# A change to a kernel

A Trainium2 kernel in Tile for eight cores. Each change is traced through the code before it is run; then its result is given, and at the end why.

## The inputs

From the reference program:

~~~python
kernel_name = 'mk_prb_d1_jaxref_r8_7519e2'
~~~

The reference program's inputs, by name, type and shape, before any split over the cores:

~~~text
L0_attn_x: bfloat16 [4, 1024, 128]
L0_attn_rby: bfloat16 [3]
L0_attn_Wq: bfloat16 [128, 128]
L0_attn_bq: bfloat16 [128]
L0_attn_Wk: bfloat16 [128, 128]
L0_attn_bk: bfloat16 [128]
L0_attn_Wv: bfloat16 [128, 128]
L0_attn_bv: bfloat16 [128]
L0_attn_Wo: bfloat16 [128, 128]
L0_attn_bo: bfloat16 [128]
L0_attn_ln_gamma: bfloat16 [128]
L0_attn_ln_beta: bfloat16 [128]
L0_ffn_gate_w: bfloat16 [128, 8]
L0_ffn_gate_b: bfloat16 [8]
L0_ffn_w1: bfloat16 [8, 128, 512]
L0_ffn_b1: bfloat16 [8, 512]
L0_ffn_w2: bfloat16 [8, 512, 128]
L0_ffn_b2: bfloat16 [8, 128]
~~~

## The kernel

This version passes the check below. Lines that stand in the diff are not repeated here, as marked.

~~~python
import math
from contextlib import ExitStack
import ml_dtypes
import numpy as np
import concourse.bass as bass
from concourse import mybir
from concourse.kernels.custom_comms.mesh import tile_mesh_allgather_device
F32 = mybir.dt.float32
BF16 = mybir.dt.bfloat16
I32 = mybir.dt.int32
U32 = mybir.dt.uint32
ALU = mybir.AluOpType
ACT = mybir.ActivationFunctionType
AX = mybir.AxisListType
EG = mybir.EngineType
SHIFT = 35.0
MEAN_LIMIT = 30.0
SPREAD_LIMIT = 85.0
EPS = 1e-5
# ... lines 20 to 25 stand in the diff
    nc = tc.nc
    out = outs[0]
    v, s, g, pe_, sy = nc.vector, nc.scalar, nc.gpsimd, nc.tensor, nc.sync
    x = ins["L0_attn_x"]
    with ExitStack() as ctx:
        P1 = ctx.enter_context(tc.sbuf_pool(name="p1", bufs=1))
        WK = ctx.enter_context(tc.sbuf_pool(name="wk", bufs=2))
        PT = ctx.enter_context(tc.sbuf_pool(name="pt", bufs=4))
        HT = ctx.enter_context(tc.sbuf_pool(name="ht", bufs=3))
        SL = ctx.enter_context(tc.sbuf_pool(name="slow", bufs=1))
        psS = ctx.enter_context(tc.psum_pool(name="psS", bufs=2))
        psA = ctx.enter_context(tc.psum_pool(name="psA", bufs=1))
        psF = ctx.enter_context(tc.psum_pool(name="psF", bufs=3))
        def sb(shape, dt, name):
            return P1.tile(shape, dt, name=name)
        def fbank(shape=(128, 512), dt=F32):
            return psF.tile(list(shape), dt, name="f", tag="f")
        p_idx = np.arange(128)
        cst = np.zeros((128, 10), dtype=np.float32)
        cst[:, 0] = 10000.0 ** (-2.0 * (2 * (p_idx // 2)) / 128.0) / (2.0 * math.pi)
        cst[:, 1] = 768.0 + 0.25 * (p_idx % 2)
        for i in range(8):
            cst[:, 2 + i] = ((p_idx // 8) % 8 == i)
        mats = np.concatenate([np.eye(128), (p_idx[:, None] // 8 == p_idx[None, :] // 8)], axis=1).astype(ml_dtypes.bfloat16)
        cst_d, mats_d = nc.inline_tensor(cst, name="cst"), nc.inline_tensor(mats, name="mats")
        own = nc.partition_id() % 2
        oth = 1 - own
        xt = sb([128, 2, 4, 128], BF16, "xt")
        xtf = xt[:].rearrange("p h j d -> p (h j d)")
        rby = sb([128, 3], BF16, "rby")
        ct = sb([128, 10], F32, "ct")
        cm = sb([128, 2, 128], BF16, "cm")
        wall = sb([128, 4, 128], BF16, "wall")
        colb = sb([128, 4], BF16, "colb")
        w1 = sb([128, 8, 512], BF16, "w1")
        w2 = sb([128, 8, 4, 128], BF16, "w2")
        b1 = sb([128, 8, 4], BF16, "b1")
        gw = sb([128, 8], BF16, "gw")
        gbias = sb([128, 8], BF16, "gbias")
        gb = sb([128, 2, 128], BF16, "gb")
        b2 = sb([128, 128], BF16, "b2")
        pos = sb([128, 512], F32, "pos")
        V = sb([128, 8, 16, 9], BF16, "V")
        ones = sb([128, 128], BF16, "ones")
        io8 = sb([128, 8], F32, "io8")
        mpad = sb([128, 4, 128], BF16, "mpad")
        sc = sb([128, 8], F32, "sc")
        warm = sb([128, 2], F32, "warm")
        u = sb([128, 2, 512], F32, "u")
        ph = sb([128, 2, 512], I32, "ph")
        offs = sb([128, 2], F32, "offs")
        peT = sb([128, 1024], BF16, "peT")
        xn = sb([128, 2, 4, 128], BF16, "xn")
        rstd = sb([128, 8], F32, "rstd")
        nmr = sb([128, 8], F32, "nmr")
        mv = sb([128, 8, 2], F32, "mv")
        wT = sb([128, 4, 128], BF16, "wT")
        cols = sb([128, 4], F32, "cols")
        sbq = sb([128, 1], F32, "sbq")
        sm0 = sb([128, 1], F32, "sm0")
        hT = sb([128, 1024], BF16, "hT")
        KT = sb([128, 1024], BF16, "KT")
        QT = sb([128, 512], BF16, "QT")
        QP = sb([128, 8, 512], BF16, "QP")
        xnTo = sb([128, 512], BF16, "xnTo")
        hbT = sb([128, 512], BF16, "hbT")
        acc = sb([128, 4, 128], F32, "acc")
        mask = sb([128, 4, 8], F32, "mask")
        maskT = sb([128, 512], BF16, "maskT")
        flagi = sb([128, 1], I32, "flagi")
        O = sb([128, 4, 128], BF16, "O")
        gam = sb([128, 128], F32, "gam")
        idb, bd = cm[:, 0], cm[:, 1]
        hm = ct[:, 2:10]
        def rsqrt_ops(dst, var, eps, n, tag):
            a = WK.tile([128, n], F32, name=tag + "a", tag=tag + "a")
            na = WK.tile([128, n], F32, name=tag + "n", tag=tag + "n")
            y = WK.tile([128, n], F32, name=tag + "y", tag=tag + "y")
            t = WK.tile([128, n], F32, name=tag + "t", tag=tag + "t")
            ops = [
                lambda: v.tensor_scalar(a[:], var, eps, None, op0=ALU.add),
                lambda: v.tensor_scalar(na[:], var, eps, -0.5, op0=ALU.add, op1=ALU.mult),
                lambda: v.tensor_scalar(t[:].bitcast(I32), a[:].bitcast(I32), 1, None, op0=ALU.logical_shift_right),
                lambda: v.tensor_scalar(y[:].bitcast(I32), t[:].bitcast(I32), -1.0, float(MAGIC), op0=ALU.mult, op1=ALU.add),
            ]
            for it in range(2):
                ops += [
                    lambda: v.tensor_tensor(t[:], y[:], y[:], op=ALU.mult),
                    lambda: v.tensor_tensor(t[:], t[:], na[:], op=ALU.mult),
                    lambda d=(dst if it == 1 else y[:]): v.scalar_tensor_tensor(d, t[:], 1.5, y[:], op0=ALU.add, op1=ALU.mult),
                ]
            return ops
# ... lines 118 to 229 stand in the diff
            groups += [(ci, i, kb, per) for i in range(8) for kb in range(0, 8, per)]
        NG = len(groups)
        ps_of, pt_of = {}, {}
        def scores(n):
            ci, i, kb, per = groups[n]
            j0, nj = CHUNKS[ci]
            t = ps_of.get(n)
            if t is None:
                t = psS.tile([128, 2, 512], F32, name="sg")
            for k in range(per):
                for hi in range(2):
                    r = slice(hi * 64, hi * 64 + 64)
                    pe_.matmul(t[:, hi, k * nj * 128:(k + 1) * nj * 128], KT[r, (kb + k) * 128:(kb + k + 1) * 128],
# ... lines 243 to 282 stand in the diff
            v.tensor_scalar(kb[:], kb[:], 1.0 / 1024.0, None, op0=ALU.mult)
            dk = sb([128, 1024], BF16, "dk")
            v.tensor_scalar(dk[:], KT[:], kb[:], None, op0=ALU.subtract)
            v.tensor_tensor(dk[:], dk[:], dk[:], op=ALU.mult)
            qq = sb([128, 512], BF16, "qq")
            v.tensor_tensor(qq[:], QT[:], QT[:], op=ALU.mult)
            qk = sb([128, 512], BF16, "qk")
            v.tensor_scalar(qk[:], QT[:], kb[:], None, op0=ALU.mult)
            mx = sb([128, 4], F32, "mx")
            yield
            for i, src in enumerate([dk[:, 0:512], dk[:, 512:1024], qq[:], qk[:]]):
                f = fbank()
                pe_.matmul(f[:], bd, src, start=True, stop=True)
                v.tensor_reduce(out=mx[:, i:i + 1], in_=f[:], op=ALU.max, axis=AX.X, apply_absolute_value=(i == 3))
                yield
            v.tensor_tensor(mx[:, 0:1], mx[:, 0:1], mx[:, 1:2], op=ALU.max)
            v.tensor_tensor(mx[:, 0:1], mx[:, 0:1], mx[:, 2:3], op=ALU.mult)
            v.tensor_scalar(mx[:, 0:1], mx[:, 0:1], SPREAD_LIMIT * SPREAD_LIMIT, None, op0=ALU.is_le)
            v.tensor_scalar(mx[:, 3:4], mx[:, 3:4], MEAN_LIMIT, None, op0=ALU.is_le)
            fl = sb([128, 1], BF16, "fl")
            v.tensor_tensor(fl[:], mx[:, 0:1], mx[:, 3:4], op=ALU.mult)
            f = fbank()
            pe_.matmul(f[:, 0:1], ones[:], fl[:], start=True, stop=True)
            v.tensor_copy(flagi[:], f[:, 0:1])
            yield
        def ffn():
            v.tensor_scalar(hbT[:], hT[:, 0:512], cols[:, 3:4], None, op0=ALU.add)
            v.tensor_scalar(sc[:, 3:4], rby[:, 2:3], 0.1 * math.sin(2.0 * math.pi * 0.5), 1.0, op0=ALU.mult, op1=ALU.add)
            v.tensor_scalar(sc[:, 4:5], rby[:, 1:2], 0.1 * EPS, EPS, op0=ALU.mult, op1=ALU.add)
            v.tensor_scalar(sc[:, 5:6], rby[:, 0:1], 0.1, 1.0, op0=ALU.mult, op1=ALU.add)
            v.scalar_tensor_tensor(sc[:, 5:6], rby[:, 2:3], 0.05, sc[:, 5:6], op0=ALU.mult, op1=ALU.add)
            v.tensor_scalar(gam[:], gb[:, 0], sc[:, 5:6], None, op0=ALU.mult)
            v.tensor_tensor(acc[:], xtf[:, bass.ds(own * 512, 512)].rearrange("p (j d) -> p j d", j=4), gb[:, 1:2, :].to_broadcast([128, 4, 128]), op=ALU.add)
            yield
            lg = sb([128, 4, 8], F32, "lg")
            f = fbank()
            for j in range(4):
                pe_.matmul(f[:, j * 8:j * 8 + 8], xnTo[:, j * 128:(j + 1) * 128], gw[:], start=True, stop=True)
            v.tensor_tensor(lg[:], f[:, 0:32].rearrange("p (j e) -> p j e", e=8),
                            gbias[:].unsqueeze(1).to_broadcast([128, 4, 8]), op=ALU.add)
            for j in range(4):
                m8 = WK.tile([128, 8], F32, name="m8")
                i8 = WK.tile([128, 8], U32, name="i8")
                f8 = WK.tile([128, 2], F32, name="f8")
                mk = WK.tile([128, 8], F32, name="mk")
                v.max(m8[:], lg[:, j])
                v.max_index(i8[:], m8[:], lg[:, j])
                v.tensor_copy(f8[:], i8[:, 0:2])
# ... lines 331 to 366 stand in the diff
            s.activation(pt[:, :, 0:w], ps_of[n][:, :, 0:w], ACT.Exp, bias=-SHIFT)
            pt_of[n] = pt
        avs = [None]
        rden = sb([128, 2, 2, 4], F32, "rden")
        def pv(n):
            pt = pt_of[n]
            ci, i, kb, per = groups[n]
            j0, nj = CHUNKS[ci]
            if kb == 0 and i % 2 == 0:
                avs[0] = psA.tile([128, 2, 2, 4, 9], F32, name="av")
            av = avs[0]
            for k in range(per):
                for hi in range(2):
                    for j in range(nj):
                        c = k * nj * 128 + j * 128
                        pe_.matmul(av[:, i % 2, hi, j], pt[:, hi, c:c + 128], V[:, kb + k, hi * 8 + i],
                                   start=(kb + k == 0 and i % 2 == 0 and hi == 0 and j == 0), stop=(kb + k == 7),
                                   skip_group_check=True)
            if kb + per == 8 and i % 2 == 1:
                v.reciprocal(rden[:, :, :, 0:nj], av[:, :, :, 0:nj, 8])
                for hi in range(2):
                    c = hi * 64 + (i - 1) * 8
                    v.tensor_tensor(O[:, j0:j0 + nj, c:c + 16].rearrange("p j (g d) -> p g j d", d=8),
                                    av[:, :, hi, 0:nj, 0:8], rden[:, :, hi, 0:nj].unsqueeze(3).to_broadcast([128, 2, nj, 8]),
                                    op=ALU.mult)
        ov = out.rearrange("b s d -> (b s) d").rearrange("(r p j) d -> p r j d", r=8, p=128, j=4)
        U = sb([128, 4, 128], F32, "U")
        mv2 = sb([128, 4, 2], F32, "mv2")
        rs2 = sb([128, 4], F32, "rs2")
        OT = sb([128, 4, 128], BF16, "OT")
        def project(ci):
            j0, nj = CHUNKS[ci]
            last = ci == len(CHUNKS) - 1
# ... lines 400 to 408 stand in the diff
                v.bn_aggr(mv2[:, j0 + j], st2[:])
            js = slice(j0, j0 + nj)
            if last:
                s.activation(rs2[:, js], mv2[:, js, 1], ACT.Sqrt, bias=sc[:, 4:5])
            for j in range(nj):
                v.scalar_tensor_tensor(U[:, j0 + j], yp[:, j], mv2[:, j0 + j, 0:1], gam[:], op0=ALU.subtract, op1=ALU.mult)
            if last:
                v.reciprocal(rs2[:, js], rs2[:, js])
            else:
                for op in rsqrt_ops(rs2[:, js], mv2[:, js, 1], sc[:, 4:5], nj, "r2"):
                    op()
        def send(ci):
            j0, nj = CHUNKS[ci]
            mine = sb([128, nj, 128], BF16, "mine%d" % ci)
            every = sb([128, 8, nj, 128], BF16, "every%d" % ci)
            for j in range(nj):
                v.scalar_tensor_tensor(mine[:, j], U[:, j0 + j], rs2[:, j0 + j:j0 + j + 1], acc[:, j0 + j],
                                       op0=ALU.mult, op1=ALU.add)
            tile_mesh_allgather_device(tc, every[:].rearrange("p r j d -> p r (j d)"), mine[:].rearrange("p j d -> p (j d)"),
                                       "R p f -> S p R f", replica_groups=[list(range(8))])
            sy.dma_start(out=ov[:, 0:4, j0:j0 + nj], in_=every[:, 0:4])
            s.dma_start(out=ov[:, 4:8, j0:j0 + nj], in_=every[:, 4:8])
        def slow_path():
            Os = SL.tile([128, 4, 128], BF16, name="Os")
            Osf = Os[:].rearrange("p j d -> p (j d)")
            QPf = QP[:].rearrange("p i q -> p (i q)")
            Vf = V[:].rearrange("p k h d -> p k (h d)")
            with tc.For_i(0, 32, 1) as ij:
                i, j = ij // 4, ij % 4
                qs = SL.tile([128, 128], BF16, name="qs")
                v.tensor_copy(qs[:], QPf[:, bass.ds(ij * 128, 128)])
                for hi in range(2):
                    r = slice(hi * 64, hi * 64 + 64)
                    m2 = SL.tile([128, 2], F32, name="m2")
                    m = SL.tile([128, 1], F32, name="m")
                    pr = SL.tile([128, 1024], BF16, name="pr")
                    sps = []
                    for c in range(2):
                        sp = fbank()
                        pe_.matmul(sp[:], qs[r, :], KT[r, c * 512:(c + 1) * 512], start=True, stop=True)
                        v.tensor_reduce(out=m2[:, c:c + 1], in_=sp[:], op=ALU.max, axis=AX.X)
                        sps.append(sp)
                    v.tensor_tensor(m[:], m2[:, 0:1], m2[:, 1:2], op=ALU.max)
                    v.tensor_scalar(m[:], m[:], -1.0, None, op0=ALU.mult)
                    for c in range(2):
                        s.activation(pr[:, c * 512:(c + 1) * 512], sps[c][:], ACT.Exp, bias=m[:])
                    prT = SL.tile([128, 8, 128], BF16, name="prT")
                    for c in range(2):
                        tp = fbank((128, 4, 128), BF16)
                        for k in range(4):
                            pe_.transpose(tp[:, k], pr[:, (4 * c + k) * 128:(4 * c + k + 1) * 128], idb)
                        v.tensor_copy(prT[:, 4 * c:4 * c + 4], tp[:])
                    op = fbank()
                    for k in range(8):
                        pe_.matmul(op[:, 0:9], prT[:, k], Vf[:, k, bass.ds(i * 9 + hi * 72, 9)], start=(k == 0), stop=(k == 7))
                    rr = SL.tile([128, 1], F32, name="rr")
                    v.reciprocal(rr[:], op[:, 8:9])
                    v.tensor_scalar(Osf[:, bass.ds(j * 128 + i * 8 + hi * 64, 8)], op[:, 0:8], rr[:], None, op0=ALU.mult)
            OsT = SL.tile([128, 4, 128], BF16, name="OsT")
            tp = fbank((128, 4, 128), BF16)
            for j in range(4):
                pe_.transpose(tp[:, j], Os[:, j], idb)
            v.tensor_scalar(OsT[:], tp[:], sc[:, 3:4], None, op0=ALU.mult)
            f = fbank()
            pe_.matmul(f[:], wT[:, 3], OsT[:].rearrange("p j q -> p (j q)"), start=True, stop=True)
            v.tensor_tensor(hbT[:], hbT[:], f[:], op=ALU.add)
            v.memset(QP[:], 0.0)
            v.memset(V[:, :, :, 0:8], 0.0)
# ... lines 477 to 494 stand in the diff
                pv(n)
                pv(n + 1)
                if n < GUARD_AT:
                    next(gd, None)
# ... lines 499 to 510 stand in the diff
~~~

## The check

Each version is built for the chip and then run in the instruction-level simulator with its race detector on. The run must end, and the outputs must be finite and agree with the reference within bounds. A version can fail by a data race, a semaphore race, a deadlock, NaN or inf, wrong values, a read of memory that it has not written, or a refusal by the build. The simulator fills memory that was never written with NaN and refuses most reads of bytes that still belong to an earlier tile. Tile gives a tile its slot at its first write; tiles of one tag take their slots in the order in which the code first writes them, while other ready work may be reordered; a deadlock over slots is found when the kernel is built.

## Change 1, to the kernel above

~~~diff
--- before.py
+++ after.py
@@ -20,6 +20,7 @@
 MAGIC = 0x5F3759DF
 CHUNKS = [(0, 3), (3, 1)]
 GUARD_AT = 16
+PROJECT_AT = 70
 def input_shard_spec():
     return {"L0_attn_x": (("core_a", "core_b"), None, None)}
 def kernel(tc, ins, outs):
@@ -118,112 +119,105 @@
         with tc.manual_schedule(engines={EG.PE, EG.Activation, EG.DVE, EG.Pool}):
             xv = x[0].rearrange("(h p j) d -> p h j d", h=2, p=128, j=4)
             with nc.allow_non_contiguous_dma(reason="small bias"):
+                sy.dma_start(out=rby[:], in_=ins["L0_attn_rby"][None, :].to_broadcast([128, 3]))
+                s.dma_start(out=xt[:, 1], in_=xv[:, 1])
                 sy.dma_start(out=xt[:, 0], in_=xv[:, 0])
-                s.dma_start(out=xt[:, 1], in_=xv[:, 1])
-                sy.dma_start(out=rby[:], in_=ins["L0_attn_rby"][None, :].to_broadcast([128, 3]))
                 s.dma_start(out=ct[:], in_=cst_d[:, :])
                 sy.dma_start(out=cm[:].rearrange("p a b -> p (a b)"), in_=mats_d[:, :])
-                for i, n in ((1, "q"), (0, "k")):
+                for i, n in ((1, "q"), (0, "k"), (2, "v"), (3, "o")):
                     sy.dma_start(out=wall[:, i], in_=ins["L0_attn_W" + n][:, :])
-                    sy.dma_start(out=colb[:, 1 - i:2 - i], in_=ins["L0_attn_b" + n][:].unsqueeze(1))
-                for i, n in ((2, "v"), (3, "o")):
-                    sy.dma_start(out=wall[:, i], in_=ins["L0_attn_W" + n][:, :])
-                    sy.dma_start(out=colb[:, i:i + 1], in_=ins["L0_attn_b" + n][:].unsqueeze(1))
+                    k = {"q": 0, "k": 1, "v": 2, "o": 3}[n]
+                    sy.dma_start(out=colb[:, k:k + 1], in_=ins["L0_attn_b" + n][:].unsqueeze(1))
                 for q in range(4):
                     sy.dma_start(out=w1[:, 2 * q:2 * q + 2], in_=ins["L0_ffn_w1"][2 * q:2 * q + 2].rearrange("e h f -> h e f"))
                     sy.dma_start(out=w2[:, 2 * q:2 * q + 2],
                                  in_=ins["L0_ffn_w2"][2 * q:2 * q + 2].rearrange("e (p c) h -> p e c h", c=4))
                 g.iota(pos[:].rearrange("p (j q) -> p j q", j=4), pattern=[[1, 4], [4, 128]], base=0,
                        channel_multiplier=0, allow_small_or_imprecise_dtypes=True)
+                g.dma_start(out=gw[:], in_=ins["L0_ffn_gate_w"][:, :])
+                g.dma_start(out=gbias[:], in_=ins["L0_ffn_gate_b"][None, :].to_broadcast([128, 8]))
+                g.dma_start(out=b1[:], in_=ins["L0_ffn_b1"].rearrange("e (p c) -> p e c", c=4))
+                g.memset(b2[:], 0.0)
+                g.dma_start(out=gb[:, 0], in_=ins["L0_attn_ln_gamma"][None, :].to_broadcast([128, 128]))
+                g.dma_start(out=gb[:, 1], in_=ins["L0_attn_ln_beta"][None, :].to_broadcast([128, 128]))
+                g.dma_start(out=b2[0:8, :], in_=ins["L0_ffn_b2"][:, :])
                 g.memset(V[:, :, :, 8:9], 1.0)
                 pm = 0.1 * math.sin(2.0 * math.pi * 0.25)
                 v.memset(warm[:], 0.0)
                 s.activation(warm[:, 0:1], warm[:, 1:2], ACT.Sin)
-                def stats(dyn, k):
-                    for j in range(4):
-                        st = WK.tile([128, 6], F32, name="st%d" % (k * 4 + j))
-                        yield lambda st=st, j=j: v.bn_stats(st[:], xtf[:, bass.ds(dyn * 512 + j * 128, 128)])
-                        yield lambda st=st, j=j: v.bn_aggr(mv[:, k * 4 + j], st[:])
-                so = list(stats(own, 0))
-                for i in (0, 2, 1, 4, 3, 6, 5, 7):
-                    so[i]()
-                v.tensor_scalar(sc[:, 0:1], rby[:, 2:3], pm, 1.0, op0=ALU.mult, op1=ALU.add)
-                rs_own = rsqrt_ops(rstd[:, 0:4], mv[:, 0:4, 1], EPS, 4, "r10")
-                rs_oth = rsqrt_ops(rstd[:, 4:8], mv[:, 4:8, 1], EPS, 4, "r11")
-                st_o = list(stats(oth, 1))
-                rs_own[0]()
-                v.reciprocal(sc[:, 0:1], sc[:, 0:1])
-                rs_own[1]()
-                rs_own[2]()
-                v.tensor_tensor(sc[:, 0:1], sc[:, 0:1], ct[:, 0:1], op=ALU.mult)
-                rs_own[3]()
-                st_o[0]()
-                v.scalar_tensor_tensor(offs[:, 1:2], sc[:, 0:1], 512.0, ct[:, 1:2], op0=ALU.mult, op1=ALU.add)
-                v.tensor_copy(offs[:, 0:1], ct[:, 1:2])
+                sc_ops = [
+                    lambda: v.tensor_scalar(sc[:, 0:1], rby[:, 2:3], pm, 1.0, op0=ALU.mult, op1=ALU.add),
+                    lambda: v.reciprocal(sc[:, 0:1], sc[:, 0:1]),
+                    lambda: v.tensor_tensor(sc[:, 0:1], sc[:, 0:1], ct[:, 0:1], op=ALU.mult),
+                    lambda: v.scalar_tensor_tensor(offs[:, 1:2], sc[:, 0:1], 512.0, ct[:, 1:2], op0=ALU.mult, op1=ALU.add),
+                    lambda: v.tensor_copy(offs[:, 0:1], ct[:, 1:2]),
+                ]
+                scale_ops = [
+                    lambda: v.tensor_scalar(sc[:, 1:2], rby[:, 0:1], 0.1, 1.0, op0=ALU.mult, op1=ALU.add),
+                    lambda: v.scalar_tensor_tensor(sc[:, 1:2], rby[:, 1:2], 0.05, sc[:, 1:2], op0=ALU.mult, op1=ALU.add),
+                    lambda: v.scalar_tensor_tensor(sc[:, 1:2], rby[:, 2:3], 0.15, sc[:, 1:2], op0=ALU.mult, op1=ALU.add),
+                    lambda: v.tensor_scalar(sc[:, 1:2], sc[:, 1:2], 1.0 / math.sqrt(8.0), None, op0=ALU.mult),
+                    lambda: v.tensor_tensor(sm0[:], hm[:, 0:1], sc[:, 1:2], op=ALU.mult),
+                    lambda: v.tensor_copy(cols[:, 0:2], colb[:, 0:2]),
+                    lambda: v.tensor_tensor(sbq[:], cols[:, 0:1], sc[:, 1:2], op=ALU.mult),
+                ]
+                sts = []
+                for k in range(8):
+                    st = WK.tile([128, 6], F32, name="st%d" % k)
+                    dyn = own if k < 4 else oth
+                    v.bn_stats(st[:], xtf[:, bass.ds(dyn * 512 + (k % 4) * 128, 128)])
+                    sts.append(st)
+                    if k == 0:
+                        sc_ops.pop(0)()
+                    if k >= 1:
+                        v.bn_aggr(mv[:, k - 1], sts[k - 1][:])
+                    if k >= 3 and sc_ops:
+                        sc_ops.pop(0)()
+                v.bn_aggr(mv[:, 7], sts[7][:])
                 s.activation(u[:, 0], pos[:], ACT.Identity, scale=sc[:, 0:1], bias=offs[:, bass.ds(own, 1)])
                 s.activation(u[:, 1], pos[:], ACT.Identity, scale=sc[:, 0:1], bias=offs[:, bass.ds(oth, 1)])
-                rs_own[4]()
-                st_o[2]()
-                rs_own[5]()
-                st_o[1]()
-                rs_own[6]()
-                st_o[4]()
-                rs_own[7]()
-                st_o[3]()
-                st_o[6]()
-                rs_own[8]()
-                v.tensor_scalar(ph[:, 0], u[:, 0].bitcast(I32), 18, 18, op0=ALU.logical_shift_left, op1=ALU.logical_shift_right)
-                rs_own[9]()
-                st_o[5]()
-                st_o[7]()
+                def phase(k):
+                    v.tensor_scalar(ph[:, k], u[:, k].bitcast(I32), 18, 18, op0=ALU.logical_shift_left, op1=ALU.logical_shift_right)
+                    s.activation(peT[:, k * 512:k * 512 + 512], ph[:, k], ACT.Sin, scale=-6.283185 / 16384.0, bias=3.1415925)
+                rs = rsqrt_ops(rstd[:], mv[:, :, 1], EPS, 8, "r1")
+                for k, op in enumerate(rs):
+                    op()
+                    if k == 4:
+                        phase(0)
+                    elif k == 8:
+                        phase(1)
+                    elif k not in (0, len(rs) - 1) and scale_ops:
+                        scale_ops.pop(0)()
+                v.scalar_tensor_tensor(nmr[:, 4:8], mv[:, 4:8, 0], -1.0, rstd[:, 4:8], op0=ALU.mult, op1=ALU.mult)
                 for j in range(4):
                     v.tensor_scalar(xn[:, 0, j], xtf[:, bass.ds(own * 512 + j * 128, 128)], mv[:, j, 0:1], rstd[:, j:j + 1],
                                     op0=ALU.subtract, op1=ALU.mult)
-                v.tensor_scalar(ph[:, 1], u[:, 1].bitcast(I32), 18, 18, op0=ALU.logical_shift_left, op1=ALU.logical_shift_right)
-                wps = fbank((128, 2, 128), BF16)
-                for i in range(2):
-                    pe_.transpose(wps[:, 1 - i], wall[:, 1 - i], idb)
-                s.copy(wT[:, 0:2], wps[:])
-                s.activation(peT[:, 0:512], ph[:, 0], ACT.Sin, scale=-6.283185 / 16384.0, bias=3.1415925)
-                s.activation(peT[:, 512:1024], ph[:, 1], ACT.Sin, scale=-6.283185 / 16384.0, bias=3.1415925)
-                s.activation(warm[:, 0:1], peT[:, 1023:1024], ACT.Exp)
+                for j in range(4):
+                    g.tensor_scalar(xn[:, 1, j], xtf[:, bass.ds(oth * 512 + j * 128, 128)], rstd[:, 4 + j:5 + j], nmr[:, 4 + j:5 + j],
+                                    op0=ALU.mult, op1=ALU.add)
+                for op in scale_ops:
+                    op()
+                for i in (0, 2):
+                    wps = fbank((128, 2, 128), BF16)
+                    for k in (1, 0):
+                        pe_.transpose(wps[:, k], wall[:, i + k], idb)
+                    if i == 2:
+                        s.activation(warm[:, 0:1], peT[:, 1023:1024], ACT.Exp)
+                    s.copy(wT[:, i:i + 2], wps[:])
                 tpo = fbank((128, 4, 128), BF16)
                 for j in range(4):
                     pe_.transpose(tpo[:, j], xn[:, 0, j], idb)
-                rs_oth[0]()
-                v.tensor_scalar(sc[:, 1:2], rby[:, 0:1], 0.1, 1.0, op0=ALU.mult, op1=ALU.add)
-                rs_oth[1]()
-                rs_oth[2]()
-                v.scalar_tensor_tensor(sc[:, 1:2], rby[:, 1:2], 0.05, sc[:, 1:2], op0=ALU.mult, op1=ALU.add)
-                rs_oth[3]()
                 v.tensor_tensor(hT[:, 0:512], tpo[:].rearrange("p j q -> p (j q)"), peT[:, 0:512], op=ALU.add)
                 qp = fbank()
                 pe_.matmul(qp[:], wT[:, 1], hT[:, 0:512], start=True, stop=True)
                 kp = psS.tile([128, 2, 512], F32, name="sg")
                 pe_.matmul(kp[:, 0], wT[:, 0], hT[:, 0:512], start=True, stop=True)
-                v.scalar_tensor_tensor(sc[:, 1:2], rby[:, 2:3], 0.15, sc[:, 1:2], op0=ALU.mult, op1=ALU.add)
-                rs_oth[4]()
-                v.tensor_scalar(sc[:, 1:2], sc[:, 1:2], 1.0 / math.sqrt(8.0), None, op0=ALU.mult)
-                rs_oth[5]()
-                v.tensor_copy(cols[:, 0:2], colb[:, 0:2])
-                rs_oth[6]()
-                v.tensor_tensor(sm0[:], hm[:, 0:1], sc[:, 1:2], op=ALU.mult)
-                rs_oth[7]()
-                v.tensor_tensor(sbq[:], cols[:, 0:1], sc[:, 1:2], op=ALU.mult)
-                rs_oth[8]()
                 v.tensor_scalar(QP[:, 0], qp[:], cols[:, 0:1], sm0[:], op0=ALU.add, op1=ALU.mult)
                 s.activation(KT[:, 0:512], kp[:, 0], ACT.Identity, bias=cols[:, 1:2])
-                rs_oth[9]()
                 s.activation(QT[:], qp[:], ACT.Identity, scale=sc[:, 1:2], bias=sbq[:])
-                v.scalar_tensor_tensor(nmr[:, 4:8], mv[:, 4:8, 0], -1.0, rstd[:, 4:8], op0=ALU.mult, op1=ALU.mult)
+                vp = fbank((128, 4, 128))
                 for j in range(4):
-                    g.tensor_scalar(xn[:, 1, j], xtf[:, bass.ds(oth * 512 + j * 128, 128)], rstd[:, 4 + j:5 + j], nmr[:, 4 + j:5 + j],
-                                    op0=ALU.mult, op1=ALU.add)
-                wps2 = fbank((128, 2, 128), BF16)
-                for i in range(2):
-                    pe_.transpose(wps2[:, i], wall[:, 2 + i], idb)
-                v.tensor_copy(wT[:, 2:4], wps2[:])
-                v.tensor_copy(xnTo[:], tpo[:].rearrange("p j q -> p (j q)"))
+                    pe_.matmul(vp[:, j], hT[:, j * 128:(j + 1) * 128], wT[:, 2], start=True, stop=True)
         groups = []
         for ci, (j0, nj) in enumerate(CHUNKS):
             per = max(1, 4 // nj)
@@ -243,40 +237,29 @@
                                QP[r, i, j0 * 128:(j0 + nj) * 128], start=True, stop=True)
             ps_of[n] = t
         with tc.manual_schedule(engines={EG.PE, EG.Activation, EG.DVE, EG.Pool}):
-            with nc.allow_non_contiguous_dma(reason="small bias"):
-                scores(0)
-                tpx = fbank((128, 4, 128), BF16)
-                for j in range(4):
-                    pe_.transpose(tpx[:, j], xn[:, 1, j], idb)
-                v.tensor_tensor(hT[:, 512:1024], tpx[:].rearrange("p j q -> p (j q)"), peT[:, 512:1024], op=ALU.add)
-                vps = []
-                for h in range(2):
-                    vp = fbank((128, 4, 128))
-                    if h == 1:
-                        kp2 = fbank()
-                        pe_.matmul(kp2[:], wT[:, 0], hT[:, 512:1024], start=True, stop=True)
-                        v.tensor_scalar(KT[:, 512:1024], kp2[:], cols[:, 1:2], None, op0=ALU.add)
-                    for j in range(4):
-                        k = h * 4 + j
-                        pe_.matmul(vp[:, j], hT[:, k * 128:(k + 1) * 128], wT[:, 2], start=True, stop=True)
-                    v.tensor_copy(V[:, h * 4:h * 4 + 4, :, 0:8], vp[:].rearrange("p j (h d) -> p j h d", d=8))
-                    if h == 0:
-                        scores(1)
-                v.tensor_copy(cols[:, 2:4], colb[:, 2:4])
-                for i in range(1, 3):
-                    g.tensor_scalar(QP[:, i], QT[:], hm[:, i:i + 1], 1.0, op0=ALU.mult, op1=ALU.mult)
-                g.memset(ones[:], 1.0)
-                g.iota(io8[:], pattern=[[1, 8]], base=0, channel_multiplier=0, allow_small_or_imprecise_dtypes=True)
-                g.memset(mpad[:], 0.0)
-                g.memset(b2[:], 0.0)
-                g.dma_start(out=gw[:], in_=ins["L0_ffn_gate_w"][:, :])
-                g.dma_start(out=gbias[:], in_=ins["L0_ffn_gate_b"][None, :].to_broadcast([128, 8]))
-                g.dma_start(out=b1[:], in_=ins["L0_ffn_b1"].rearrange("e (p c) -> p e c", c=4))
-                g.dma_start(out=gb[:, 0], in_=ins["L0_attn_ln_gamma"][None, :].to_broadcast([128, 128]))
-                g.dma_start(out=gb[:, 1], in_=ins["L0_attn_ln_beta"][None, :].to_broadcast([128, 128]))
-                g.dma_start(out=b2[0:8, :], in_=ins["L0_ffn_b2"][:, :])
-                for i in range(3, 8):
-                    g.tensor_scalar(QP[:, i], QT[:], hm[:, i:i + 1], 1.0, op0=ALU.mult, op1=ALU.mult)
+            scores(0)
+            v.tensor_copy(xnTo[:], tpo[:].rearrange("p j q -> p (j q)"))
+            tpx = fbank((128, 4, 128), BF16)
+            for j in range(4):
+                pe_.transpose(tpx[:, j], xn[:, 1, j], idb)
+            v.tensor_tensor(hT[:, 512:1024], tpx[:].rearrange("p j q -> p (j q)"), peT[:, 512:1024], op=ALU.add)
+            v.tensor_copy(V[:, 0:4, :, 0:8], vp[:].rearrange("p j (h d) -> p j h d", d=8))
+            scores(1)
+            kp2 = fbank()
+            pe_.matmul(kp2[:], wT[:, 0], hT[:, 512:1024], start=True, stop=True)
+            v.tensor_scalar(KT[:, 512:1024], kp2[:], cols[:, 1:2], None, op0=ALU.add)
+            vp = fbank((128, 4, 128))
+            for j in range(4):
+                pe_.matmul(vp[:, j], hT[:, 512 + j * 128:640 + j * 128], wT[:, 2], start=True, stop=True)
+            v.tensor_copy(V[:, 4:8, :, 0:8], vp[:].rearrange("p j (h d) -> p j h d", d=8))
+            v.tensor_copy(cols[:, 2:4], colb[:, 2:4])
+            for i in range(1, 3):
+                g.tensor_scalar(QP[:, i], QT[:], hm[:, i:i + 1], 1.0, op0=ALU.mult, op1=ALU.mult)
+            g.memset(ones[:], 1.0)
+            g.iota(io8[:], pattern=[[1, 8]], base=0, channel_multiplier=0, allow_small_or_imprecise_dtypes=True)
+            g.memset(mpad[:], 0.0)
+            for i in range(3, 8):
+                g.tensor_scalar(QP[:, i], QT[:], hm[:, i:i + 1], 1.0, op0=ALU.mult, op1=ALU.mult)
         def guard():
             kb = sb([128, 1], F32, "kb")
             v.tensor_reduce(out=kb[:], in_=KT[:], op=ALU.add, axis=AX.X)
@@ -331,36 +314,47 @@
                 v.tensor_scalar(mk[:], io8[:], f8[:, 0:1], None, op0=ALU.is_equal)
                 v.scalar_tensor_tensor(mask[:, j], io8[:], f8[:, 1:2], mk[:], op0=ALU.is_equal, op1=ALU.max)
             v.tensor_copy(mpad[:, :, 0:8], mask[:])
-            yield
-            f = fbank((128, 4, 128), BF16)
-            for j in range(4):
-                pe_.transpose(f[:, j], mpad[:, j], idb)
-            v.tensor_copy(maskT[:].rearrange("p (j q) -> p j q", j=4), f[:])
-            f = fbank()
-            for j in range(4):
-                pe_.matmul(f[:, j * 128:(j + 1) * 128], maskT[:, j * 128:(j + 1) * 128], b2[:], start=True, stop=True)
-            v.tensor_tensor(acc[:], acc[:], f[:].rearrange("p (j d) -> p j d", j=4), op=ALU.add)
-            yield
             b1f = sb([128, 8, 4], F32, "b1f")
             v.tensor_copy(b1f[:], b1[:])
-            for e in range(8):
-                h1 = HT.tile([128, 4, 512], BF16, name="h1")
+            yield
+            h1 = {}
+            l2 = {}
+            def up(e, c):
+                if c == 0:
+                    h1[e] = HT.tile([128, 4, 512], BF16, name="h1")
+                f = fbank()
+                pe_.matmul(f[:], w1[:, e].rearrange("p (q c) -> p q c", c=4)[:, :, c], xnTo[:], start=True, stop=True)
+                v.tensor_scalar(h1[e][:, c], f[:], b1f[:, e, c:c + 1], 0.0, op0=ALU.add, op1=ALU.max)
+            def down(e, j):
+                if j == 0:
+                    l2[e] = fbank()
+                f = l2[e]
                 for c in range(4):
+                    pe_.matmul(f[:, j * 128:(j + 1) * 128], h1[e][:, c, j * 128:(j + 1) * 128], w2[:, e, c],
+                               start=(c == 0), stop=(c == 3))
+                v.scalar_tensor_tensor(acc[:, j], f[:, j * 128:(j + 1) * 128], mask[:, j, e:e + 1], acc[:, j],
+                                       op0=ALU.mult, op1=ALU.add)
+            def mask_bias(step):
+                if step == 0:
+                    f = fbank((128, 4, 128), BF16)
+                    for j in range(4):
+                        pe_.transpose(f[:, j], mpad[:, j], idb)
+                    v.tensor_copy(maskT[:].rearrange("p (j q) -> p j q", j=4), f[:])
+                else:
                     f = fbank()
-                    pe_.matmul(f[:], w1[:, e].rearrange("p (q c) -> p q c", c=4)[:, :, c], xnTo[:], start=True, stop=True)
-                    v.tensor_scalar(h1[:, c], f[:], b1f[:, e, c:c + 1], 0.0, op0=ALU.add, op1=ALU.max)
-                    yield
-                f = fbank()
-                for j in range(4):
-                    for c in range(4):
-                        pe_.matmul(f[:, j * 128:(j + 1) * 128], h1[:, c, j * 128:(j + 1) * 128], w2[:, e, c],
-                                   start=(c == 0), stop=(c == 3))
-                    if j < 3:
+                    for j in range(4):
+                        pe_.matmul(f[:, j * 128:(j + 1) * 128], maskT[:, j * 128:(j + 1) * 128], b2[:], start=True, stop=True)
+                    v.tensor_tensor(acc[:], acc[:], f[:].rearrange("p (j d) -> p j d", j=4), op=ALU.add)
+            for e in range(9):
+                for c in range(4):
+                    if e < 8:
+                        up(e, c)
                         yield
-                for j in range(4):
-                    v.scalar_tensor_tensor(acc[:, j], f[:, j * 128:(j + 1) * 128], mask[:, j, e:e + 1], acc[:, j],
-                                           op0=ALU.mult, op1=ALU.add)
-                yield
+                    if e > 0:
+                        down(e - 1, c)
+                        yield
+                    elif c >= 2:
+                        mask_bias(c - 2)
         def probs(n):
             w = groups[n][3] * CHUNKS[groups[n][0]][1] * 128
             pt = PT.tile([128, 2, 512], BF16, name="pt")
@@ -400,9 +394,12 @@
             ot = fbank((128, 4, 128), BF16)
             yp = fbank((128, 4, 128))
             for j in range(nj):
-                pe_.matmul(yp[:, j], hbT[:, (j0 + j) * 128:(j0 + j + 1) * 128], idb, start=True, stop=False)
                 pe_.transpose(ot[:, j], O[:, j0 + j], idb)
                 v.tensor_scalar(OT[:, j0 + j], ot[:, j], cols[:, 2:3], sc[:, 3:4], op0=ALU.add, op1=ALU.mult)
+            if not last:
+                yield
+            for j in range(nj):
+                pe_.matmul(yp[:, j], hbT[:, (j0 + j) * 128:(j0 + j + 1) * 128], idb, start=True, stop=False)
                 pe_.matmul(yp[:, j], OT[:, j0 + j], wT[:, 3], start=False, stop=True)
                 st2 = WK.tile([128, 6], F32, name="st2")
                 v.bn_stats(st2[:], yp[:, j])
@@ -477,18 +474,19 @@
             v.memset(O[:], 0.0)
         gd, bg = guard(), ffn()
         n_first = sum(1 for gr in groups if gr[0] == 0)
-        for n in range(0, NG, 2):
-            if n == GUARD_AT:
-                for _ in gd:
-                    pass
-                flag = nc.values_load(flagi[0:1, 0:1], min_val=0, max_val=128)
-                with tc.If(flag < 128):
-                    slow_path()
-                    scores(n)
-                    scores(n + 1)
-            probs(n)
-            probs(n + 1)
-            with tc.manual_schedule(engines={EG.PE}):
+        first_proj = None
+        with tc.manual_schedule(engines={EG.PE}):
+            for n in range(0, NG, 2):
+                if n == GUARD_AT:
+                    for _ in gd:
+                        pass
+                    flag = nc.values_load(flagi[0:1, 0:1], min_val=0, max_val=128)
+                    with tc.If(flag < 128):
+                        slow_path()
+                        scores(n)
+                        scores(n + 1)
+                probs(n)
+                probs(n + 1)
                 if n + 2 < NG:
                     scores(n + 2)
                     scores(n + 3)
@@ -499,12 +497,16 @@
                     next(gd, None)
                 if n >= 4:
                     next(bg, None)
+                if n >= 6:
                     next(bg, None)
-            if n == n_first + 2:
-                project(0)
-            if n == NG - 6:
-                for _ in bg:
-                    pass
-                send(0)
-        project(1)
+                if n == PROJECT_AT:
+                    first_proj = project(0)
+                    next(first_proj)
+                if n == PROJECT_AT + 2:
+                    next(first_proj, None)
+                    for _ in bg:
+                        pass
+                    send(0)
+            for _ in project(1):
+                pass
         send(1)
~~~

### Trace

1. Hunks, in the diff's order.
   - Header: adds `PROJECT_AT = 70`.
   - First manual block: reorders the loads of `rby` and `xt`, and merges the two loops that load `wall` and `colb`. Six Pool DMAs and `g.memset(b2[:], 0.0)` move up.
   - Same block: the statistics become one loop over `st0`..`st7`, with one `rsqrt_ops` over 8 columns (tags `r1*`). `wps` is built in a loop over `(0, 2)`, and the first `vp` moves here.
   - Second manual block: `xnTo` copy, `tpx`, `vp`, `kp2` and a second `vp`, all in psF tag `f`. Its DMAs are gone.
   - `ffn`: `up`, `down` and `mask_bias`; `l2[e]` (tag `f`) and `h1[e]` (HT) stay live across yields.
   - `project`: becomes a generator, with all `ot` work before `yp`.
   - Main loop: one PE manual schedule encloses everything, including `tc.If`, `slow_path` and `send(0)`.

2. Loads. The `colb` map `{"q": 0, "k": 1, "v": 2, "o": 3}` can be compared with the old indices. There, `1 - i` gave q 0 and k 1, and `i` gave v 2 and o 3, so the columns are equal. `wall[:, i]` keeps k=0, q=1, v=2, o=3. `b2` is cleared first and rows 0 to 7 are loaded after it, an overlap that Tile orders. The moved DMAs stay inside `allow_non_contiguous_dma`, and the second block no longer issues any.

3. Is every `sc_ops` entry emitted before `u` needs it? Trip k=0 pops the first. Trips 3, 4, 5 and 6 pop the reciprocal, the product, `offs[:, 1:2]` and `offs[:, 0:1]`. All five are out before `s.activation(u[:, 0], ...)`. `bn_aggr(mv[:, k - 1], ...)` covers columns 0 to 6, and the line after the loop covers 7. `st2` is also a name used in `project`; both tiles are [128, 6] and the earlier one has long been read.

4. `rsqrt_ops` returns 4 + 6 = 10 operations. Index 4 runs `phase(0)` and index 8 `phase(1)`. Indices 1, 2, 3, 5, 6 and 7 pop six scale operations, and the seventh (`sbq`) runs in `for op in scale_ops`. So `sm0`, `cols[:, 0:2]` and `sbq` precede `QP[:, 0]`, `KT` and `QT`. `rstd[:]` takes all 8 columns from `mv[:, :, 1]`. `nmr[:, 4:8]` follows index 9, before the Pool use of it. Pool reads only SBUF there: `xtf`, `rstd`, `nmr`. No lambda captures a loop variable late, since the `rsqrt_ops` default argument fixes `d`.

5. Weights: for i=0, `wps[:, k]` holds the transpose of `wall[:, k]`, and `wT[:, 0:2]` receives it. For i=2 the same holds for 2 and 3. The warm Exp reads `peT[:, 1023:1024]`, written by `phase(1)` earlier on the same engine, and Tile tracks that read after write.

6. Can the pre-loop order over psF (3 slots) lock? First writes run `wps`, `wps`, `tpo`, `qp`, `vp`, `tpx`, `kp2`, `vp`. `qp` needs a slot from the first `wps`, freed by `s.copy`; `vp` needs the second, freed likewise. `tpx` needs one more: `qp` is freed by the `QP[:, 0]` and `QT` reads, both before it. The live set is then `tpo`, `vp`, `tpx`. `kp2` takes the slot that `tensor_copy(xnTo...)`, the `hT` add or the first V copy frees, all earlier in DVE order. The second `vp` also finds one. No PE instruction waits on a later line.

7. psS has 2 slots: `kp`, then `scores(0)`, then `scores(1)`. The third needs `kp`, freed by the `KT[:, 0:512]` activation. `scores(0)` and `scores(1)` read KT columns 0 to 255, already written. `KT[:, 512:1024]` is written before the loop, and PE first reads it at `scores(4)`. V is complete in both halves before `pv`, with its ninth column from `g.memset(V[:, :, :, 8:9], 1.0)`.

8. PSUM accumulation: `vp` holds four single-matmul groups in one bank, each `start=True`. By the Trainium skill's PSUM page a `first_mm` clears bits and not data, so completed groups survive. `down` runs each four-matmul group j to its stop before j+1 starts. It then reads j on DVE, perhaps close to PE's next write of the same bank; Tile serializes same-bank pairs of two engines. In `project` the `hbT` matmul is followed directly by its `OT` partner, so no second start falls between.

9. `ffn` slots: `l2[e]` lives over `down(e, 0)`..`down(e, 3)`, with three `up` tiles between. One held slot plus one transient needs 2 of 3. `h1` needs e and e-1, so 2 of HT's 3. `mask_bias(0)` falls in e=0 after `up(0, 2)`, and `mask_bias(1)` after `up(0, 3)`; both precede `down(0, 0)`, when no `l2` is live. `mask` and `mpad` are written before the second yield, `b1f` too. At e=8 no `up` is called, only `down(7, c)`, so indices stay in range. Guard tiles are written and reduced within one resumption.

10. Groups: chunk 0 has per=1, giving 64; chunk 1 has per=4, giving 16; NG=80. By n=16, bg has advanced once at n=4 and twice at n=6..14, 11 resumptions. Yields are 1 and 2, then `up(0, 0..3)` at 3 to 6, `up(1, 0)` 7, `down(0, 0)` 8, `up(1, 1)` 9, `down(0, 1)` 10, `up(1, 2)` 11. So `l2[0]` is live across the If and the For_i inside it, a new condition: the old sequence reached n=16 between banks.

11. Does `slow_path` fit in the remaining 2 slots? Per `hi` it holds two `sp` tiles, both released by the Exp activations. Those need only `m`, which comes from the same two tiles. The `tp` tiles then come one at a time, each freed by the `prT` copy, and `op` is freed by the `Osf` write. The maximum is 2 live, so it fits. `ps_of[16]` and `ps_of[17]` are live over the If too and are rewritten through `ps_of.get(n)`. Group 16 is i=2, kb=0, so no `av` is open. `hbT` and `sc[:, 3:4]` come from the first bg step at n=4.

12. Is the If inside `manual_schedule(engines={EG.PE})` accepted? The printed lines show no rule on it, and the context's code is not shown. This remains a residual risk, as does `send(0)` inside the context.

13. `ffn` yields 2 + 4 + 56 + 4 = 66 times. By the end of n=70 there are 1 + 33·2 = 67 resumptions, so bg is exhausted before `project(0)` starts. `O[:, 0:3]` is finished by `pv(63)` at n=62. At n=70 only `ot` is taken. At n=72 the default in `next(first_proj, None)` absorbs the end, `rs2` is set, `acc` is final, and `send(0)` reads both. `project(1)` skips the yield and is drained by the for loop, after `pv(79)`.

14. Weighing: no operand, name or slot order fails in the printed lines. The riskiest new access is `l2[0]` held over the slow path; it closes by the two-tile maximum of step 11, with `s.activation(pr[...], sps[c][:], ...)` freeing both. The wide manual schedule around control flow is the only open point and rests on unseen code. The forecast is a pass; a slot deadlock or a builder refusal would be the next most likely.

Verdict before the run: it passes the check (chance of passing: 76 in 100).

### Result

The version deadlocked.

~~~text
concourse.bass_interp.DeadlockException: Deadlock detected!
Tile f_684 (needed by I-665, BassTileConditionalBlock from kernel.py::484) is waiting for a slot of tag 'f' (without tag= or offset=, a tile's tag is its name) of pool 'psF' (bufs=3); only 1 of that tag's slots is held (by f_609), but this control-flow block can't start until as many are free as its body uses.
If the tiles on a line above must be live at the same time, raise bufs= for their tag or give some of them another tag.
Core 0, ins I-775, InstActivation from kernel.py::361 deadlocked waiting for instruction I-770, InstMatmult from kernel.py::236 to complete in instruction I-775
Core 0, ins I-775, InstActivation from kernel.py::361 deadlocked waiting for instruction I-771, InstMatmult from kernel.py::236 to complete in instruction I-775
Core 0, ins I-777, InstActivation from kernel.py::361 deadlocked waiting for instruction I-775, InstActivation from kernel.py::361 to start in instruction I-777
Core 0, ins I-779, InstMatmult from kernel.py::236 deadlocked waiting for instruction I-767, InstMemset from kernel.py::472 to complete in instruction I-779
Core 0, ins I-779, InstMatmult from kernel.py::236 deadlocked waiting for instruction I-665, BassTileConditionalBlock from kernel.py::484 to start in instruction I-779
Core 0, ins I-780, InstMatmult from kernel.py::236 deadlocked waiting for instruction I-767, InstMemset from kernel.py::472 to complete in instruction I-780
Core 0, ins I-780, InstMatmult from kernel.py::236 deadlocked waiting for instruction I-779, InstMatmult from kernel.py::236 to start in instruction I-780
Core 0, ins I-782, InstMatmult from kernel.py::236 deadlocked waiting for instruction I-767, InstMemset from
~~~

## Trying a fix

The message says that the conditional block I-665 cannot start: f_684 needs a psF slot, and f_609 holds one of three. The block must find free as many slots as its body uses, here evidently all three. Steps 10 and 11 saw a bank live across the If, but counted only two live tiles in the body. Recounted, bg is resumed once at n=4 and twice at each of n=6..14: 11 times, ending after up(1, 2). down(0, 0) was the eighth, so l2[0], likely f_609, is held for down(0, 2) and down(0, 3), which the code places after the If. The split of down over yields set this off. A repair can close that bank first. Three more resumptions do so; psF cannot grow, since psS, psA and psF already fill eight banks. The nested For_i has no psF bank held around it.

~~~diff
--- before.py
+++ after.py
@@ -479,4 +479,6 @@
             for n in range(0, NG, 2):
                 if n == GUARD_AT:
+                    for _ in range(3):
+                        next(bg, None)
                     for _ in gd:
                         pass
~~~

Resumptions 12 to 14 run down(0, 2), up(1, 3) and down(0, 3), so the last read of l2[0] comes before the If, and down(1, 0) is only the sixteenth. All three psF slots can then be free. h1[1] stays live, but slow_path takes nothing from HT. ffn still ends before project(0). The remaining risk is the wide PE schedule around control flow and the send, which the deadlock may have hidden. Chance of passing: 84 in 100.

The patched version passed the check.

The run confirms that closing `l2[0]` before the If lets the block start, and that the If and `send(0)` are accepted inside the PE schedule; it was not a run on a chip. The patch cures the fault for the check. One sentence of the try needs correcting: the split of a bank over yields did not by itself set the fault off, because the old `ffn` also yielded between the column groups of its output bank. The new order of `up` and `down`, with 11 resumptions in place of 12, put the If inside such a bank. It gives up the placing of three `ffn` steps among later score groups. The count in `range(3)` depends on `GUARD_AT`, on both `bg` thresholds and on the yields of `ffn`, so a change to any of them needs a recount.

## Why change 1 failed

The message gives the rule for this block: it starts only when its body's slots of tag `f` are free together. The slot held is that of `l2[0]`: after 11 resumptions no other psF tile of the code before the If has a use left after it. That the demand here is all three is inferred from one held slot being too many. Before the change, 12 resumptions of `ffn` preceded the If and ended after expert 1's first `h1` column, with expert 0's bank finished and no `ffn` tile of tag `f` open.

On a chip. The build stops while the instructions are being ordered, so no program exists and nothing reaches a chip.

The trace in hindsight. Step 11 went wrong: "The maximum is 2 live, so it fits." It assumed that a block takes slots tile by tile as they fall free, as in straight code. Step 10 had already found the deciding fact, that "`l2[0]` is live across the If", and step 14 closed it on the two-tile maximum.

That Tile schedules the contents of an If as one discrete unit should have raised the question of what the unit must own before it starts. The exact rule on the count is stated only by the message.

Step 12 asked whether the If is accepted within the PE manual schedule, and the patched version shows that it is. It did not ask what PE order holds back: the last uses of the open bank. The recounts of steps 10 and 13 hold: 11 resumptions before n=16, 66 yields, and 67 resumptions by the end of n=70. In the patched version three more come before the If, so `bg` is still exhausted before `project(0)`.

To carry over. When, inside a PE manual schedule, a generator that keeps a PSUM tile open across yields is interleaved around a `tc.If`, count its resumptions up to the If and subtract its tiles of a tag still open, which the block itself does not use, from that tag's `bufs`. Compare the rest with what the whole block demands of that tag at its start, not with the peak of tiles live inside it.
